# A change to a kernel

A Trainium2 kernel in raw Bass. Each change is traced through the code before it is run; then its result is given, and at the end why.

## The inputs

From the reference program:

~~~python
kernel_name = 'mk_adaln_d1_jaxref_r8_2bd802'
~~~

The reference program's inputs, by name, type and shape:

~~~text
L0_attn_x: float32 [8, 512, 128]
L0_attn_Wqkv: float32 [384, 128]
L0_attn_bqkv: float32 [384]
L0_attn_Wout: float32 [128, 128]
L0_attn_bout: float32 [128]
L0_attn_gamma: float32 [128]
L0_attn_beta: float32 [128]
L0_ffn_ln1_w: float32 [128]
L0_ffn_ln1_b: float32 [128]
L0_ffn_w_qkv: float32 [128, 384]
L0_ffn_w_proj: float32 [128, 128]
L0_ffn_ln2_w: float32 [128]
L0_ffn_ln2_b: float32 [128]
L0_ffn_gate_w: float32 [128, 8]
L0_ffn_gate_b: float32 [8]
L0_ffn_w1: float32 [8, 128, 512]
L0_ffn_w2: float32 [8, 512, 128]
L0_c: float32 [8, 128]
L0_wmod: float32 [128, 768]
~~~

## The kernel

This version passes the check below. Parts that the changes do not touch are left out, as marked.

~~~python
import concourse.bass as bass
from concourse import mybir
from contextlib import ExitStack
import math
F32 = mybir.dt.float32
BF16 = mybir.dt.bfloat16
I32 = mybir.dt.int32
U32 = mybir.dt.uint32
ALU = mybir.AluOpType
ACT = mybir.ActivationFunctionType
AX = mybir.AxisListType.X
P = 128
B = 8
L = 512
D = 128
H = 16
E = D // H
C = L // P
T = B * C
NE = 8
# ... lines 21 to 23 left out
G = 4
GH = H // G
VW = 32
S = H // 2
KR = 6 * E
HALF = P // 2
LN_EPS = 1e-5
FEAT_EPS = 1e-4
NM = 6
# ... lines 33 to 36 left out
LIN_HALF = [(p // GH) % 2 for p in range(H)]
LIN_SLOT = [GH * (p // (2 * GH)) + p % GH for p in range(H)]
# ... lines 39 to 53 left out
def adaln_kernel(nc, x, wqkv, bqkv, wout, bout, gamma, beta, ln1_w, ln1_b, w_qkv, w_proj,
# ... lines 55 to 58 left out
     k.gate_w, k.gate_b, k.w1, k.w2, k.c_in, k.wmod, k.consts, k.out) = (
        x, wqkv, bqkv, wout, bout, gamma, beta, ln1_w, ln1_b, w_qkv, w_proj, ln2_w, ln2_b,
        gate_w, gate_b, w1, w2, c_in, wmod, consts, out)
    top = ExitStack()
    with top:
        def sb(name, shape, dt=F32, ctx=top):
            return ctx.enter_context(nc.sbuf_tensor(name, shape, dt))
        k.bank = [top.enter_context(nc.psum_tensor(f"bank{i}", [P, 4 * P], F32)) for i in range(4)]
        k.pair = [top.enter_context(nc.psum_tensor(f"pair{i}", [P, 8 * P], F32)) for i in range(2)]
        k.bank += [k.pair[0][:, 0:512], k.pair[0][:, 512:1024], k.pair[1][:, 0:512], k.pair[1][:, 512:1024]]
        k.x_all = sb("x_all", [P, T * D])
# ... lines 70 to 74 left out
        k.ks = [sb(f"k_stack{i}", [P, S, L], BF16) for i in range(2)]
        k.vp = [sb(f"values{i}", [P, C, H, E + 1]) for i in range(2)]
# ... lines 77 to 79 left out
        first = [sum(sizes[0:i]) for i in range(len(sizes))]
        k.mod4, k.c_space, k.b_space, k.a_space = (arena[:, i:i + n] for i, n in zip(first, sizes))
        k.w1_all, k.w2_all = arena[:, 0:NE * HID], arena[:, NE * HID:2 * NE * HID]
        k.places = k.b_space[:, 0:T * D]
        k.gb_all = sb("gb_all", [P, B * D])
        k.G_OF, k.B_OF, k.CB_OF, k.SB_OF = 0, B * D, 2 * B * D, 3 * B * D
        k.cst = sb("cst", [P, C_ALL])
        k.ident = k.cst[:, C_ID:C_ID + P]
        k.causal = k.cst[:, C_CAUSAL:C_CAUSAL + P]
        k.den_row = sb("den_row", [P, 1])
        k.den_eps = sb("den_eps", [P, 1])
        k.hmask = k.cst[:, C_HMASK:C_HMASK + H]
        k.wlt = sb("wlt", [P, 3 * D])
        k.woutt = sb("woutt", [P, D])
        k.wsm = sb("wsm", [P, 3 * D])
        k.wproj = sb("wproj", [P, D])
        k.gatew = sb("gatew", [P, NE])
        k.bq2 = sb("bq2", [P, 4])
        k.lnw = sb("lnw", [P, 4])
        k.ca1t = sb("ca1t", [P, B])
        k.sat = sb("sat", [P, B])
        k.rows = sb("rows", [P, 2 * D])
        k.BV, k.BO = k.rows[:, 0:D], k.rows[:, D:2 * D]
        k.gateb = sb("gateb", [P, NE])
        k.spare = sb("spare", [P, 1])
        k.halfneg = sb("halfneg", [P, C])
        def tiles(ap, n):
            return ap.rearrange("p (c d) -> p c d", c=n)
        def rep(ap, n):
            return ap.unsqueeze(1).to_broadcast([P, n, ap.shape[1]])
        k.linear_dram = nc.dram_tensor("linear_parts", [B, 6, P, L], BF16).ap()
        k.softmax_dram = nc.dram_tensor("softmax_parts", [B, 6, P, L], BF16).ap()
        k.mod_dram = nc.dram_tensor("modulation", [5, B, D], F32).ap()
        k.rows_dram = nc.dram_tensor("token_rows", [T * P, 3 * D], F32).ap()
# ... lines 114 to 302 stand in the diff
    if isinstance(value, int) and value <= 0:
        return
    eng.wait_ge(sem, value)
def store_parts(sp, dst, parts, stored):
    sp.dma_start(dst.rearrange("z p l -> p z l"), parts[:]).then_inc(stored, 16)
STACK_LOADS = [(side, half, i) for i in range(3) for side in range(2) for half in range(2)]
N_STACK = len(STACK_LOADS) * 16
FIRST, REST = slice(0, S // 2), slice(S // 2, S)
def load_stack(sp, k, dram, u, b, side, half, i, loaded, slots=slice(0, S)):
    n, first = 3 - i, HALF * half + E * (0, 3, 5)[i]
    dst = (k.ks if side else k.qs)[u][first:first + E * n, slots].rearrange("p s l -> p (s l)")
    src = dram[b].rearrange("(z i) (h e s) l -> z h e i s l", z=2, h=2, e=E)[side, half][:, :, slots].rearrange(
        "e i s l -> e i (s l)")
    src = src[:, 0:n] if side else src[:, i:i + 1].to_broadcast([E, n, src.shape[2]])
    sp.dma_start(dst, src).then_inc(loaded, 16)
def carve(space):
    at = [0]
    names = "abcd"
    def piece(shape, dt=F32, parts=P):
        n = math.prod(shape) // (2 if dt is BF16 else 1)
        ap = space[0:parts, at[0]:at[0] + n]
        at[0] += n
        if dt is BF16:
            ap = ap.bitcast(BF16)
        axes = names[0:len(shape)]
        sizes = {axis: size for axis, size in zip(axes, shape)}
        return ap.rearrange("p (" + " ".join(axes) + ") -> p " + " ".join(axes), **sizes) if len(shape) > 1 else ap
    return piece
def attention(nc, k):
    with ExitStack() as ctx:
        def sem(name):
            return ctx.enter_context(nc.semaphore(name))
        qs, ks, vp = k.qs, k.ks, k.vp
        W = C * D
        NS = 2 * C
        NL = C * G // 2
        a, b, c = carve(k.a_space), carve(k.b_space), carve(k.c_space)
        a_st, a_mv, a_ve = a([C, 6]), a([C, 2]), a([C])
        a_rs, a_nb, a_nm = a([C]), a([C]), a([C])
# ... lines 342 to 347 stand in the diff
        den = b([2, H])
# ... lines 349 to 359 left out
        half, cen, sq, gy = d([D]), d([D]), d([D]), d([D])
# ... lines 361 to 363 left out
        rows_out = k.tiles(k.a_space[:, 5504 - 3 * D * C:], C)
# ... lines 365 to 370 stand in the diff
        a_s_nb, a_s_xn, a_s_tr, a_s_ht = sem("a_shift"), sem("a_normed"), sem("a_transposed"), sem("a_h_ready")
        a_s_pj, a_s_ex, a_s_rl, a_s_ph = sem("a_projected"), sem("a_exp"), sem("a_relu"), sem("a_features")
        a_s_p1, a_s_r1, a_s_p2, a_s_p3 = sem("a_part1"), sem("a_rest1"), sem("a_part2"), sem("a_part3")
        a_s_v, a_s_vc, a_s_kt, a_s_kc = sem("a_v"), sem("a_v_copied"), sem("a_k_transposed"), sem("a_k_copied")
        a_s_ps, s_first = sem("a_parts_stored"), sem("first_stacks")
        b_first_semaphore = s_first.num
        s_init, s_pad, s_vp = sem("b_init"), sem("b_states_cleared"), sem("b_values")
        s_at, s_am, s_sm, s_sp = sem("b_products"), sem("b_masked"), sem("b_state"), sem("b_state_masked")
        s_nm, s_nt, s_tr = sem("b_numerators"), sem("b_numerators_out"), sem("b_turned")
# ... lines 380 to 394 left out
        b_nm, b_tr, b_oy = k.bank[2], k.bank[3], k.bank[4]
# ... lines 396 to 402 left out
        def of(a, b):
# ... lines 404 to 410 left out
        def row(vector, b):
            return k.rep(k.mod4[:, vector + b * D:vector + (b + 1) * D], C)
# ... lines 413 to 444 left out
        with nc.Block() as block:
            @block.sync
            def _(sp):
# ... lines 448 to 464 left out
                def weights(e):
                    if e == 0:
                        sp.wait_ge(c_s_ps, 16 * B)
                        sp.wait_ge(c_s_v, B)
# ... lines 469 to 476 stand in the diff
                        sp.wait_ge(a_s_p3, 2 * a + 2)
# ... lines 478 to 488 stand in the diff
                    if s >= B - 1:
                        n = s - (B - 1)
                        sp.wait_ge(s_at, NL * (B - 1 + n))
# ... lines 492 to 498 left out
                for n in range(NB):
# ... lines 500 to 513 left out
                    if n >= G + LAG:
# ... lines 515 to 521 stand in the diff
                    pool.wait_ge(a_s_ve, a + 1)
                    wait(pool, a_s_xn, a)
                    pool.tensor_scalar(a_nm[:], a_mv[:, :, 0], -1.0, None, ALU.mult).then_inc(a_s_nm, 1)
                    pool.tensor_tensor(a_rs[:], a_ve[:], k.halfneg[:], ALU.pow).then_inc(a_s_rs, 1)
                    pool.wait_ge(a_s_nm, a + 1)
                    pool.wait_ge(a_s_rs, a + 1)
                    pool.tensor_tensor(a_nb[:], a_nm[:], a_rs[:], ALU.mult).then_inc(a_s_nb, 1)
                def a_last_part(a, z):
                    pool.wait_ge(a_s_p2, 2 * a + z + 1)
                    pool.tensor_tensor(a_parts[:, 3 * z + 2, :], a_r1[:, z, :], a_parts[:, 3 * z + 1, :],
                                       ALU.subtract).then_inc(a_s_p3, 1)
# ... lines 533 to 559 left out
                step = [0]
                def done(ins):
                    step[0] += 1
                    ins.then_inc(d_s_pl, 1)
                def after():
                    pool.wait_ge(d_s_pl, step[0])
# ... lines 566 to 574 left out
                def total(src):
                    w = D // 2
                    while w:
                        done(pool.tensor_tensor(half[:, 0:w], src[:, 0:w], src[:, w:2 * w], ALU.add))
                        after()
                        src, w = half, w // 2
                def row_rest(f):
                    row, gb = rows_out[:, f % C], k.gb_all[:, f // C * D:(f // C + 1) * D]
# ... lines 583 to 587 left out
                def rows_of(f):
# ... lines 589 to 600 left out
                    done(pool.tensor_scalar(ve[:], half[:, 0:1], 1.0 / D, LN_EPS, ALU.mult, ALU.add))
                    after()
                    done(pool.tensor_tensor(rs[:], ve[:], k.halfneg[:, 0:1], ALU.pow))
                    after()
                    wait(pool, d_s_fb, f - C + LAG + 1 if f >= C else 0)
# ... lines 606 to 613 stand in the diff
                    for d in range(NL):
                        if d == 0 and has(s + 1):
                            a_last_part(s + 1, 0)
# ... lines 617 to 623 left out
                            c_last_part(s - 3, 0)
# ... lines 625 to 630 stand in the diff
                                c_last_part(s - 3, 1)
# ... lines 632 to 667 left out
            def _(pe):
# ... lines 669 to 731 left out
                def a_turn(a):
                    pe.wait_ge(a_s_xn, a + 1)
                    wait(pe, c_s_r1, 2 * (a - 5) + 1)
                    for c in range(C):
                        last = pe.transpose(b_x[:, c * P:(c + 1) * P], a_xn[:, c * D:(c + 1) * D], k.ident)
# ... lines 737 to 742 stand in the diff
                    wait(pe, c_s_vc, a - 4)
                    pe.matmul(b_y[:], k.wlt[:, D:2 * D], a_ht[:], start=True, stop=True).then_inc(a_s_pj, 1)
                def a_value(a):
                    wait(pe, s_sp, a)
                    for c in range(C):
                        last = pe.matmul(b_z[:, c * P:(c + 1) * P], a_ht[:, c * P:(c + 1) * P], k.wlt[:, 2 * D:3 * D],
                                         start=True, stop=True)
                    last.then_inc(a_s_v, 1)
                def a_key_turn(a):
                    pe.wait_ge(a_s_ph, 2 * a + 2)
# ... lines 753 to 780 left out
                def max_scores(m, x, bank):
# ... lines 782 to 784 left out
                    qt, half, slot = x // 4, x % 2, 2 * g + x // 2 % 2
# ... lines 786 to 898 left out
                def step(n, kt):
# ... lines 900 to 937 left out
                    elif kt == 2 and n >= G:
# ... lines 939 to 949 stand in the diff
                            project((g - 5) // 2)
# ... lines 951 to 1004 left out
            def _(dve):
# ... lines 1006 to 1027 left out
                def output(q):
                    if q == 0:
                        dve.wait_ge(s_late, N_LATE)
                    dve.wait_ge(s_y, q + 1)
                    dve.tensor_tensor(tile(k.v_all, q // C, q % C), b_oy[:, 0:P], k.BO, ALU.add).then_inc(s_yc, 1)
                def stats(src, b, st, mv, ve, s_st, s_mv, s_ve, s_nb):
                    for c in range(C):
                        dve.bn_stats(st[:, c, :], tile(src, b, c)).then_inc(s_st, 1)
                    dve.wait_ge(s_st, C * (b + 1))
                    wait(dve, s_nb, b)
                    dve.memset(k.spare[:, 0:1], 0.0)
                    for c in range(C):
# ... lines 1040 to 1046 stand in the diff
                        dve.wait_ge(s_yc, C * (b + 1))
                    elif m == 1:
# ... lines 1049 to 1051 left out
                    stats((k.v_all, k.x_all, k.h_all)[m], b, c_st[:, m], c_mv[:, m], c_ve[:, m, :],
                          c_s_st[m], c_s_mv[m], c_s_ve[m], c_s_nb[m])
                def a_relu(a, z):
                    dve.wait_ge(a_s_ex, 2 * a + z + 1)
                    dve.tensor_scalar(feature(a, z), (b_x, b_y)[z][:], k.bq2[:, 2 + z:3 + z], FEAT_EPS,
                                      ALU.add, ALU.max).then_inc(a_s_rl, 1)
# ... lines 1058 to 1074 left out
                def maximum(m, x, bank):
                    qt, jj, half = x // 4, x // 2 % 2, x % 2
# ... lines 1077 to 1086 left out
                def add(f, bank):
# ... lines 1088 to 1105 left out
                def gate_bias(bank):
# ... lines 1107 to 1114 stand in the diff
                        if unit(g):
# ... lines 1116 to 1127 left out
                        if d == 2:
# ... lines 1129 to 1135 stand in the diff
                            if has(s + 2):
                                a_relu(s + 2, 0)
                            if has(s - 1):
                                c_stats(s - 1, 0)
                        if d == 5 and has(s + 2):
                            a_relu(s + 2, 1)
# ... lines 1142 to 1180 left out
                dve.tensor_tensor(logits, logits, k.tiles(b_s[1][:, 0:C * NE], C), ALU.add).then_inc(d_s_lo, 1)
            @block.scalar
            def _(act):
                def numerators_out(q):
                    act.wait_ge(s_nm, 2 * q + 2)
                    wait(act, s_tr, q - 1)
                    act.activation(nt[:, q % 2, :], b_nm[:], ACT.Identity, bias=k.den_eps[:]).then_inc(s_nt, 1)
                def output_out(q):
                    act.wait_ge(s_ot, q + 1)
# ... lines 1190 to 1195 stand in the diff
                def a_normed(a):
                    act.wait_ge(a_s_nb, a + 1)
                    wait(act, a_s_tr, a)
                    for c in range(C):
                        last = act.activation(a_xn[:, c * D:(c + 1) * D], tile(k.x_all, a, c), ACT.Identity,
                                              bias=a_nb[:, c:c + 1], scale=a_rs[:, c:c + 1])
# ... lines 1202 to 1207 stand in the diff
                    act.wait_ge(a_s_pj, 2 * a + z + 1)
                    act.activation(a_ex[:, z, :], (b_x, b_y)[z][:], ACT.Exp, bias=k.bq2[:, z:z + 1]).then_inc(a_s_ex, 1)
                def a_first_part(a, z):
                    act.wait_ge(a_s_ph, 2 * a + z + 1)
                    wait(act, a_s_ps, 16 * a)
                    act.activation(a_parts[:, 3 * z, :], feature(a, z), ACT.Copy).then_inc(a_s_p1, 1)
                def a_second_part(a, z):
                    act.wait_ge(a_s_r1, 2 * a + z + 1)
                    act.activation(a_parts[:, 3 * z + 1, :], a_r1[:, z, :], ACT.Copy).then_inc(a_s_p2, 1)
                def a_key_out(a):
                    act.wait_ge(a_s_kt, a + 1)
                    act.activation(h_of(a), k.tiles(b_y[:], C), ACT.Copy).then_inc(a_s_kc, 1)
                def c_normed(b, m):
# ... lines 1221 to 1225 left out
                    for c in range(C):
                        last = act.activation((c_xn if m == 2 else c_t)[:, c * D:(c + 1) * D],
                                              tile((k.v_all, k.x_all, k.h_all)[m], b, c), ACT.Identity,
                                              bias=c_nb[:, m, c:c + 1], scale=c_rs[:, m, c:c + 1])
# ... lines 1230 to 1246 left out
                def probs(n, kt, i):
                    x, half = i // 2, 1 - i % 2
# ... lines 1249 to 1275 left out
                def late_piece(n, kt, i):
# ... lines 1277 to 1298 left out
                    elif i == 3 and n == 3 and kt == 0:
# ... lines 1300 to 1305 stand in the diff
                        if d % 2 == 0 and chunk((g - 2) // 2):
# ... lines 1307 to 1320 left out
                                c_second_part(s - 3, 0)
# ... lines 1322 to 1327 stand in the diff
                        if d == 4:
                            if has(s + 2):
                                a_exp(s + 2, 0)
                                a_exp(s + 2, 1)
# ... lines 1332 to 1380 left out
def route(nc, k):
    with ExitStack() as ctx:
        def sb(name, shape, dt=F32):
            return ctx.enter_context(nc.sbuf_tensor(name, shape, dt))
        def sem(name):
            return ctx.enter_context(nc.semaphore(name))
# ... lines 1387 to 1395 left out
        row = sb("f_row", [P, T, NE])
# ... lines 1397 to 1411 left out
        xin = [(k.v_all if i < in_v else k.x_all)[:, i % in_v * 3 * D:(i % in_v + 1) * 3 * D] for i in range(XIN)]
        piece = carve(k.b_space[:, T * D:])
        xt = [piece([P]) for i in range(R4)]
        w1c = [k.h_all[:, i * HID:(i + 1) * HID] for i in range(R4)]
        hid = [k.fq_all[:, i * HC * P:(i + 1) * HC * P] for i in range(R4)]
# ... lines 1417 to 1425 stand in the diff
        b_t = [k.bank[2 * R3 + i] for i in range(2)]
        s_oh, s_pr, s_v, s_id = sem("f_onehot_ready"), sem("f_products"), sem("f_vector_step"), sem("f_ids_ready")
# ... lines 1428 to 1430 left out
        FIRST = k.cst[:, C_FIRST:C_FIRST + NE]
# ... lines 1432 to 1443 left out
        with nc.Block() as block:
            @block.vector
            def _(dve):
                step = [0]
                def done(ins):
                    step[0] += 1
                    ins.then_inc(s_v, 1)
                def after():
                    dve.wait_ge(s_v, step[0])
# ... lines 1453 to 1534 left out
            def _(act):
                act.wait_ge(s_in, 1)
                act.activation(ids[:, :, 0, :], inside, ACT.Copy, scale=ROW).then_inc(s_id, 1)
                def weights(j):
                    e = expert_of(act, j)
                    wait(act, s_up, j - R4 + 1)
                    act.activation(w1c[j % R4], k.w1_all[:, bass.ds(e * HID, HID)], ACT.Copy).then_inc(s_w1, 1)
                def hidden(j):
                    act.wait_ge(s_up, j + 1)
                    wait(act, s_dn, j - R4 + 1)
                    act.activation(hid[j % R4], b_up[j % R3][:], ACT.Gelu_apprx_tanh).then_inc(s_g, 1)
                act.wait_ge(k.s_w, 16 * 2 * NE)
                act.wait_ge(s_ex, 1)
                for j in range(R4 - 1):
                    weights(j)
                for j in range(MT):
                    hidden(j)
                    if j + R4 - 1 < MT:
                        weights(j + R4 - 1)
            @block.gpsimd
            def _(pool):
                pool.tensor_tensor(later[:], k.cst[:, C_BEFORE:C_BEFORE + P], k.cst[:, C_ONES:C_ONES + P], ALU.subtract
                                   ).then_inc(s_mk, 1)
                pool.memset(mask[:], 1.0).then_inc(s_mk, 1)
                pool.wait_ge(s_mk, 2)
                pool.memset(mask[:, :, 0:1], 0.0).then_inc(s_mk, 1)
                out_rows = k.out.rearrange("b l d -> (b l) d")
                def rows_at(numbers, j):
                    return bass.IndirectOffsetOnAxis(ap=numbers[:, j:j + 1], axis=0)
                def gather(j):
                    wait(pool, s_yo, j - XIN + 1)
                    pool.indirect_dma_start(xin[j % XIN], None, k.rows_dram, rows_at(fetch_u, j),
                                            bounds_check=T * P - 1, oob_is_err=False).then_inc(s_tr[j % XIN], 16)
                def scatter(j):
                    pool.wait_ge(s_yo, j + 1)
                    pool.indirect_dma_start(out_rows, rows_at(token_u, j), yo[j], None,
                                            bounds_check=T * P - 1, oob_is_err=False).then_inc(s_sc, 16)
                for i in range(C):
                    pool.wait_ge(k.s_rs[i], 16 * (T // C))
                pool.wait_ge(s_fu, 1)
                for j in range(FIRST_GATHERS):
                    gather(j)
                pool.wait_ge(s_tu, 1)
                for j in range(MT):
                    scatter(j)
                    if j + FIRST_GATHERS < MT:
                        gather(j + FIRST_GATHERS)
                pool.wait_ge(s_sc, 16 * MT)
# ... lines 1583 to 1648 left out
def kernel(**inputs):
# ... lines 1650 to 1655 left out
    for name, a in [(n, inputs[n]) for n in _INS] + [("consts", constants())]:
        a = _np.ascontiguousarray(a)
        arrays[f"in_{name}_dram"] = a
        args.append(nc.dram_tensor(f"in_{name}_dram", a.shape, _mybir.dt.from_np(a.dtype), kind="ExternalInput").ap())
# ... lines 1660 to 1663 left out
~~~

## The check

Each version is built for the chip and then run in the instruction-level simulator with its race detector on. The run must end, and the outputs must be finite and agree with the reference within bounds. A version can fail by a data race, a semaphore race, a deadlock, NaN or inf, wrong values, a read of memory that it has not written, or a refusal by the build. The simulator fills memory that was never written with NaN and refuses most reads of bytes that still belong to an earlier tile. The race detector takes semaphore waits and drains, with what follows from them, as order. Queue order serves between TensorE's matmuls and transposes, except in the row-tile case below; on another engine it does not order a compute instruction's write after an earlier compute instruction's read, whatever the distance. It also counts as data races, when nothing orders them, two engines on one PSUM bank and 32-partition quadrant, reads included; two matmuls from different row tiles of one tiling mode into one bank and quadrant; and two Pool instructions in which different Q7 cores both read or both write the same 16 partitions, the cores being counted from each operand's start partition. A wait on an engine's compute instruction covers its earlier compute instructions. Most reads of SBUF or PSUM bytes last written under another tensor's name are refused, padding included.

## Change 1, to the kernel above

~~~diff
--- before.py
+++ after.py
@@ -114,189 +114,34 @@
         k.tiles, k.rep = tiles, rep
         k.s_w = top.enter_context(nc.semaphore("experts_weights_in"))
         k.s_rs = [top.enter_context(nc.semaphore(f"rows_stored{i}")) for i in range(C)]
-        setup_phase(nc, k)
+        k.s_sc = top.enter_context(nc.semaphore("results_stored"))
         attention(nc, k)
         route(nc, k)
-def setup_phase(nc, k):
-    with ExitStack() as ctx:
-        piece = carve(k.a_space)
-        def sb(name, shape):
-            return piece(shape[1:], parts=shape[0])
-        def sem(name):
-            return ctx.enter_context(nc.semaphore(name))
-        wl_raw = sb("wl_raw", [P, 3, D])
-        wo_raw = sb("wo_raw", [P, D])
-        wo_pos = sb("wo_pos", [P, D])
-        bv_raw = sb("bv_raw", [P, D])
-        ws_raw = sb("ws_raw", [P, 3 * D])
-        c_raw = sb("c_raw", [B, D])
-        c_exp = sb("c_exp", [B, D])
-        c_rec = sb("c_rec", [B, D])
-        c_silu = sb("c_silu", [B, D])
-        ct = sb("ct", [P, B])
-        wm = sb("wm", [P, NM * D])
-        gamma_r = sb("gamma_r", [B, D])
-        beta_r = sb("beta_r", [B, D])
-        sgn = sb("sgn", [B, 2, D])
-        mag = sb("mag", [B, 2, D])
-        mrow = sb("mrow", [B, 5, D])
-        s_c = sem("conditioning_in")
-        s_w = sem("weights_in")
-        s_x = sem("x_in")
-        s_v = sem("vector_step")
-        s_e = sem("silu_exp")
-        s_t = sem("transposed")
-        s_m = sem("modulation_ready")
-        s_mr = sem("modulation_rows")
-        s_md = sem("modulation_stored")
-        k.setup_semaphores = range(s_c.num, s_md.num + 1)
-        def row(ap, p, n):
-            return ap.rearrange("(o d) -> o d", o=1).to_broadcast([p, n])
-        loads = [
-            (ws_raw[:], k.w_qkv),
-            (wo_raw[:], k.wout),
-            (bv_raw[:], row(k.bqkv[2 * D:3 * D], P, D)),
-            (gamma_r[:], row(k.gamma, B, D)),
-            (beta_r[:], row(k.beta, B, D)),
-        ]
-        for z in range(2):
-            for half in range(2):
-                rows_of = k.wqkv[z * D:(z + 1) * D, :].rearrange("(s h e) d -> h e s d", h=2, e=E)
-                bias_of = k.bqkv[z * D:(z + 1) * D].rearrange("(s h e o) -> h e s o", h=2, e=E, o=1)
-                loads.append((wl_raw[64 * half:64 * half + 64, z, :], rows_of[half]))
-                loads.append((k.bq2[64 * half:64 * half + 64, z:z + 1], bias_of[half]))
-        for p in range(0, H, GH):
-            vrows = k.wqkv[2 * D:3 * D, :].rearrange("(j h e) d -> h j e d", h=2, e=E)
-            loads.append((wl_raw[E * p:E * (p + GH), 2, :], vrows[LIN_HALF[p], LIN_SLOT[p]:LIN_SLOT[p] + GH]))
-        NL = len(loads)
-        with nc.Block() as block:
-            @block.sync
-            def _(sp):
-                for dst, src in ((c_raw[:], k.c_in), (k.cst[:], k.consts), (wm[:], k.wmod)):
-                    sp.dma_start(dst, src).then_inc(s_c, 16)
-                xv = k.x.rearrange("b (c p) d -> p (b c) d", p=P)
-                for i in range(4):
-                    sp.dma_start(k.tiles(k.x_all[:], T)[:, i * C * 2:(i + 1) * C * 2, :],
-                                 xv[:, i * C * 2:(i + 1) * C * 2, :]).then_inc(s_x, 16)
-                with nc.allow_non_contiguous_dma("columns of biases"):
-                    for dst, src in loads:
-                        sp.dma_start(dst, src).then_inc(s_w, 16)
-                sp.wait_ge(s_mr, 5)
-                sp.dma_start(k.mod_dram.rearrange("i b d -> b i d"), mrow[:]).then_inc(s_md, 16)
-                sp.wait_ge(s_x, 64)
-                sp.wait_ge(s_md, 16)
-            @block.gpsimd
-            def _(pool):
-                pool.memset(k.halfneg[:], -0.5)
-                for u in range(2):
-                    pool.memset(k.vp[u][:], 1.0)
-                for u in range(2):
-                    pool.memset(k.ks[u][:], 1.0)
-            @block.scalar
-            def _(act):
-                act.wait_ge(s_c, 48)
-                act.activation(c_exp[:], c_raw[:], ACT.Exp, scale=-1.0).then_inc(s_e, 1)
-                act.wait_ge(s_m, 2)
-                act.activation(mrow[:, 2, :], k.bank[3][0:B, 2 * D:3 * D], ACT.Copy, bias=1.0).then_inc(s_mr, 1)
-                act.activation(mrow[:, 3, :], k.bank[3][0:B, D:2 * D], ACT.Copy).then_inc(s_mr, 1)
-            @block.tensor
-            def _(pe):
-                pe.wait_ge(s_v, SILU)
-                pe.transpose(k.bank[1][:, 0:B], c_silu[:], k.ident[0:B, 0:B]).then_inc(s_t, 1)
-                pe.wait_ge(s_v, CT)
-                for j in range(2):
-                    last = pe.matmul(k.bank[2][:, j * B:(j + 1) * B], wm[:, j * D:(j + 1) * D], ct[:],
-                                     start=True, stop=True)
-                last.then_inc(s_m, 1)
-                pe.matmul(k.bank[3][0:B, :], ct[:], wm[:, 2 * D:NM * D], start=True, stop=True).then_inc(s_m, 1)
-                pe.wait_ge(s_w, 16 * NL)
-                for z in range(3):
-                    pe.transpose(k.bank[0][:, z * P:(z + 1) * P], wl_raw[:, z, :], k.ident).then_inc(s_t, 1)
-                pe.wait_ge(s_v, WO)
-                pe.transpose(k.bank[0][:, 3 * P:4 * P], wo_pos[:], k.ident).then_inc(s_t, 1)
-            @block.vector
-            def _(dve):
-                step = [0]
-                def done(ins):
-                    step[0] += 1
-                    ins.then_inc(s_v, 1)
-                def after():
-                    dve.wait_ge(s_v, step[0])
-                dve.wait_ge(s_e, 1)
-                done(dve.tensor_scalar(c_exp[:], c_exp[:], 1.0, None, ALU.add))
-                after()
-                done(dve.reciprocal(c_rec[:], c_exp[:]))
-                after()
-                done(dve.tensor_tensor(c_silu[:], c_raw[:], c_rec[:], ALU.mult))
-                assert step[0] == SILU
-                dve.wait_ge(s_t, 1)
-                done(dve.tensor_copy(ct[:], k.bank[1][:, 0:B]))
-                assert step[0] == CT
-                dve.wait_ge(s_m, 1)
-                done(dve.tensor_copy(k.sat[:], k.bank[2][:, 0:B]))
-                done(dve.tensor_scalar(k.ca1t[:], k.bank[2][:, B:2 * B], 1.0, None, ALU.add))
-                dve.wait_ge(s_m, 2)
-                dve.wait_ge(s_mr, 2)
-                mods = k.bank[3][0:B, :]
-                gates = mods.rearrange("p (i d) -> p i d", i=4)[:, 0:4:3, :]
-                done(dve.tensor_scalar(sgn[:], gates, 0.0, 2.0, ALU.is_ge, ALU.mult))
-                after()
-                done(dve.tensor_scalar(sgn[:], sgn[:], -1.0, None, ALU.add))
-                after()
-                done(dve.tensor_tensor(mag[:], gates, sgn[:], ALU.mult))
-                after()
-                done(dve.tensor_scalar(mag[:], mag[:], 0.25, None, ALU.max))
-                after()
-                dve.tensor_tensor(mrow[:, 4, :], mag[:, 1], sgn[:, 1], ALU.mult).then_inc(s_mr, 1)
-                done(dve.tensor_tensor(mag[:, 0], mag[:, 0], sgn[:, 0], ALU.mult))
-                after()
-                dve.wait_ge(s_w, 16 * NL)
-                for half in range(2):
-                    for dst, src in ((wo_pos[:], wo_raw[:]), (k.BV, bv_raw[:])):
-                        done(dve.tensor_copy(
-                            dst.rearrange("p (a h f) -> p a h f", a=2, h=2)[:, :, half, :].rearrange("p a (j e) -> p a j e", e=E),
-                            src.rearrange("p (a j h e) -> p a j h e", a=2, h=2, e=E)[:, :, :, half, :]))
-                assert step[0] == WO
-                dve.tensor_tensor(mrow[:, 0, :], mag[:, 0], gamma_r[:], ALU.mult).then_inc(s_mr, 1)
-                dve.tensor_tensor(mrow[:, 1, :], mag[:, 0], beta_r[:], ALU.mult).then_inc(s_mr, 1)
-                for z in range(2):
-                    for half in range(2):
-                        done(dve.tensor_copy(
-                            k.wsm[:, z * D + 64 * half:z * D + 64 * half + 64].rearrange("p (e s) -> p s e", e=E),
-                            ws_raw[:, z * D:(z + 1) * D].rearrange("p (s h e) -> p s h e", h=2, e=E)[:, :, half, :]))
-                for half in range(2):
-                    done(dve.tensor_copy(
-                        k.wsm[:, 2 * D:3 * D].rearrange("p (g h j e) -> p g h j e", g=G, h=2, e=E)[:, :, half],
-                        ws_raw[:, 2 * D:3 * D].rearrange("p (g j h e) -> p g j h e", g=G, h=2, e=E)[:, :, :, half, :]))
-                done(dve.tensor_scalar(k.bq2[:, 2:4], k.bq2[:, 0:2], FEAT_EPS, None, ALU.add))
-                done(dve.reduce_sum(k.den_row[:], k.ident[:, E::VW], AX))
-                after()
-                done(dve.tensor_scalar(k.den_eps[:], k.den_row[:], FEAT_EPS * E ** 0.5, None, ALU.mult))
-                dve.wait_ge(s_t, 5)
-                done(dve.tensor_copy(k.wlt[:], k.bank[0][:, 0:3 * P]))
-                done(dve.tensor_copy(k.woutt[:], k.bank[0][:, 3 * P:4 * P]))
-                after()
-SILU, CT, WO = 3, 4, 15
+SILU, CT, PROJECT, WO, SETUP = 3, 4, 12, 15, 26
 N_LATE_LOADS = 17
-def late_loads(nc, sp, k, sem):
+def late_loads(nc, sp, k, sem, stored):
     def row(ap, n):
         return ap.rearrange("(o d) -> o d", o=1).to_broadcast([P, n])
     loads = [
         (k.BO, row(k.bout, D)),
         (k.gatew[:], k.gate_w),
         (k.gateb[:], row(k.gate_b, NE)),
-        (k.mod4[:].rearrange("p (o f) -> p o f", o=1),
-         k.mod_dram[0:4].rearrange("(o i) b d -> o (i b d)", o=1).unsqueeze(0).to_broadcast([P, 1, 4 * B * D])),
-        (k.gb_all[:].rearrange("p (o f) -> p o f", o=1),
-         k.mod_dram[4:5].rearrange("o b d -> o (b d)").unsqueeze(0).to_broadcast([P, 1, B * D])),
     ]
     for i, v in enumerate((k.ln1_w, k.ln1_b, k.ln2_w, k.ln2_b)):
         loads.append((k.lnw[:, i:i + 1], v.rearrange("(d o) -> d o", o=1)))
     prow = k.w_proj.rearrange("(j h e) d -> h j e d", h=2, e=E)
     for q in range(0, H, 2):
         loads.append((k.wproj[E * q:E * (q + 2), :], prow[SOFT_HALF[q], SOFT_SLOT[q]:SOFT_SLOT[q] + 2]))
+    loads += [
+        (k.mod4[:].rearrange("p (o f) -> p o f", o=1),
+         k.mod_dram[0:4].rearrange("(o i) b d -> o (i b d)", o=1).unsqueeze(0).to_broadcast([P, 1, 4 * B * D])),
+        (k.gb_all[:].rearrange("p (o f) -> p o f", o=1),
+         k.mod_dram[4:5].rearrange("o b d -> o (b d)").unsqueeze(0).to_broadcast([P, 1, B * D])),
+    ]
     with nc.allow_non_contiguous_dma("columns of gains and shifts"):
-        for dst, src in loads:
+        for n, (dst, src) in enumerate(loads):
+            if n == len(loads) - 2:
+                sp.wait_ge(stored, 16)
             sp.dma_start(dst, src).then_inc(sem, 16)
     assert len(loads) == N_LATE_LOADS
 def wait(eng, sem, value):
@@ -342,6 +187,12 @@
         a_xn, a_ht, a_fk = a([W]), a([L]), a([L])
         a_ex, a_r1 = a([2, L]), a([2, L])
         a_parts = a([6, L], BF16)
+        raw = carve(k.c_space)
+        wl_raw, wo_raw, wo_pos, bv_raw = raw([3, D]), raw([D]), raw([D]), raw([D])
+        ws_raw, wm, ct = raw([3 * D]), raw([NM * D]), raw([B])
+        c_raw, c_exp, c_rec, c_silu = (raw([D], parts=B) for i in range(4))
+        gamma_r, beta_r = raw([D], parts=B), raw([D], parts=B)
+        sgn, mag, mrow = raw([2, D], parts=B), raw([2, D], parts=B), raw([5, D], parts=B)
         spad = [b([C - 1, H * VW]) for i in range(2)]
         nt = b([2, G * P])
         b_am = b([2, 2, GH, P])
@@ -365,6 +216,11 @@
         h = k.h_tiles
         d_nt = k.fq_all[:].rearrange("p (u g q) -> p u g q", u=2, g=G)
         pt = k.places.rearrange("p (r x h f) -> p r x h f", r=2, x=2, h=2)
+        w_s_c, w_s_k, w_s_l, w_s_b, w_s_s = (sem("conditioning_in"), sem("constants_in"), sem("linear_weights_in"),
+                                             sem("value_weights_in"), sem("softmax_weights_in"))
+        w_s_x = [sem("x0_in"), sem("x1_in"), sem("x_in")]
+        w_s_v, w_s_e, w_s_t, w_s_m = sem("vector_step"), sem("silu_exp"), sem("transposed"), sem("modulation_ready")
+        w_s_mr, w_s_md, w_s_f = sem("modulation_rows"), sem("modulation_stored"), sem("filled")
         s_late = sem("late_loads")
         a_s_st, a_s_mv, a_s_ve, a_s_rs = sem("a_stats"), sem("a_means"), sem("a_variances"), sem("a_rstd")
         a_s_nm = sem("a_mean_turned")
@@ -469,8 +325,30 @@
                     sp.dma_start(k.w1_all[:, e * HID:(e + 1) * HID], k.w1[e]).then_inc(k.s_w, 16)
                     sp.dma_start(k.w2_all[:, e * HID:(e + 1) * HID].rearrange("p (c d) -> p c d", c=HC),
                                  k.w2[e].rearrange("(c p) d -> p c d", p=P)).then_inc(k.s_w, 16)
-                sp.sem_clear(k.setup_semaphores)
-                late_loads(nc, sp, k, s_late)
+                def row(ap, p, n):
+                    return ap.rearrange("(o d) -> o d", o=1).to_broadcast([p, n])
+                xv = k.x.rearrange("b (c p) d -> p (b c) d", p=P)
+                def x_in(first, n, loaded):
+                    sp.dma_start(k.tiles(k.x_all[:], T)[:, first * C:(first + n) * C, :],
+                                 xv[:, first * C:(first + n) * C, :]).then_inc(loaded, 16)
+                sp.dma_start(c_raw, k.c_in).then_inc(w_s_c, 16)
+                x_in(0, 1, w_s_x[0])
+                sp.dma_start(k.cst[:], k.consts).then_inc(w_s_k, 16)
+                sp.dma_start(wm, k.wmod).then_inc(w_s_k, 16)
+                for p in range(0, H, GH):
+                    vrows = k.wqkv[2 * D:3 * D, :].rearrange("(j h e) d -> h j e d", h=2, e=E)
+                    sp.dma_start(wl_raw[E * p:E * (p + GH), 2, :],
+                                 vrows[LIN_HALF[p], LIN_SLOT[p]:LIN_SLOT[p] + GH]).then_inc(w_s_b, 16)
+                sp.dma_start(bv_raw, row(k.bqkv[2 * D:3 * D], P, D)).then_inc(w_s_b, 16)
+                x_in(1, 1, w_s_x[1])
+                sp.dma_start(wo_raw, k.wout).then_inc(w_s_s, 16)
+                sp.dma_start(gamma_r, row(k.gamma, B, D)).then_inc(w_s_s, 16)
+                sp.dma_start(beta_r, row(k.beta, B, D)).then_inc(w_s_s, 16)
+                sp.dma_start(ws_raw, k.w_qkv).then_inc(w_s_s, 16)
+                for i in range(2, B, 2):
+                    x_in(i, 2, w_s_x[2])
+                sp.wait_ge(w_s_mr, 5)
+                sp.dma_start(k.mod_dram.rearrange("i b d -> b i d"), mrow).then_inc(w_s_md, 16)
                 for s in STEPS:
                     a, b = s + 1, s - 3
                     if has(a):
@@ -478,11 +356,14 @@
                         store_parts(sp, k.linear_dram[a], a_parts, a_s_ps)
                         sp.wait_ge(a_s_ps, 16 * (a + 1))
                         wait(sp, s_at, NL * (a - 1))
+                        if a < 2:
+                            sp.wait_ge(w_s_f, 4 + a)
                         if a == 0:
                             for load in STACK_LOADS:
                                 load_stack(sp, k, k.linear_dram, 0, 0, *load, s_first, FIRST)
                             for load in STACK_LOADS:
                                 load_stack(sp, k, k.linear_dram, 0, 0, *load, k.s_stk[0], REST)
+                            late_loads(nc, sp, k, s_late, w_s_md)
                         else:
                             for load in STACK_LOADS:
                                 load_stack(sp, k, k.linear_dram, a % 2, a, *load, k.s_stk[a % 2])
@@ -515,7 +396,7 @@
                         store(n - G - LAG)
                 for f in range(END - LAG, T):
                     store(f)
-                sp.sem_clear(range(s_late.num, b_first_semaphore))
+                sp.sem_clear(range(w_s_c.num, b_first_semaphore))
             @block.gpsimd
             def _(pool):
                 def a_rstd(a):
@@ -606,8 +487,13 @@
                     wait(pool, k.s_rs[f % C], 16 * (f // C))
                     pool.tensor_scalar(rows_out[:, f % C, 0:D], cen[:], rs[:], None, ALU.mult).then_inc(d_s_xn, 1)
                     row_rest(f)
-                for i in range(2):
-                    pool.memset(spad[i][:], 0.0).then_inc(s_pad, 1)
+                def filled(u):
+                    pool.memset(k.ks[u][:], 1.0).then_inc(w_s_f, 1)
+                    pool.memset(spad[u][:], 0.0).then_inc(s_pad, 1)
+                pool.memset(k.halfneg[:], -0.5).then_inc(w_s_f, 1)
+                for u in range(2):
+                    pool.memset(k.vp[u][:], 1.0).then_inc(w_s_f, 1)
+                pool.wait_ge(w_s_f, 1)
                 for s in STEPS:
                     if s == -1:
                         pool.wait_ge(s_late, N_LATE)
@@ -625,6 +511,8 @@
                         if d == 3:
                             if has(s + 3):
                                 a_rstd(s + 3)
+                            if s < -1:
+                                filled(s + 3)
                             if has(s - 2):
                                 c_rstd(s - 2, 2)
                             if has(s - 3):
@@ -737,6 +625,8 @@
                     last.then_inc(a_s_tr, 1)
                 def a_query(a):
                     pe.wait_ge(a_s_ht, a + 1)
+                    if a == 0:
+                        pe.wait_ge(w_s_v, PROJECT)
                     pe.matmul(b_x[:], k.wlt[:, 0:D], a_ht[:], start=True, stop=True).then_inc(a_s_pj, 1)
                 def a_key(a):
                     wait(pe, a_s_kc, a)
@@ -939,11 +829,32 @@
                         d_turn_back(n - G, bank)
                     elif kt == 3 and n >= G:
                         d_project(n - G, bank)
-                pe.wait_ge(s_init, 1)
-                pe.wait_ge(s_pad, 2)
+                pe.wait_ge(w_s_v, SILU)
+                pe.wait_ge(w_s_k, 32)
+                pe.transpose(k.bank[1][:, 0:B], c_silu, k.ident[0:B, 0:B]).then_inc(w_s_t, 1)
+                pe.wait_ge(w_s_l, 16 * 8)
+                pe.wait_ge(w_s_b, 16 * 5)
+                for z in range(3):
+                    pe.transpose(k.bank[0][:, z * P:(z + 1) * P], wl_raw[:, z, :], k.ident).then_inc(w_s_t, 1)
+                pe.wait_ge(w_s_v, CT)
+                for j in range(2):
+                    last = pe.matmul(k.bank[2][:, j * B:(j + 1) * B], wm[:, j * D:(j + 1) * D], ct,
+                                     start=True, stop=True)
+                last.then_inc(w_s_m, 1)
                 for s in STEPS:
                     for d in range(NL):
                         g = s * NL + d
+                        if s == -2 and d == 2:
+                            pe.matmul(k.bank[3][0:B, :], ct, wm[:, 2 * D:NM * D], start=True, stop=True
+                                      ).then_inc(w_s_m, 1)
+                        if s == -2 and d == 5:
+                            pe.wait_ge(w_s_v, WO)
+                            pe.transpose(k.bank[0][:, 3 * P:4 * P], wo_pos, k.ident).then_inc(w_s_t, 1)
+                        if s == -1 and d == NL - 1:
+                            pe.wait_ge(w_s_v, SETUP)
+                            pe.wait_ge(w_s_mr, 5)
+                            pe.wait_ge(s_init, 1)
+                            pe.wait_ge(s_pad, 2)
                         if d % 2 == 0 and chunk((g - 4) // 2):
                             turn_back((g - 4) // 2)
                         if d % 2 == 1 and chunk((g - 5) // 2):
@@ -1040,7 +951,82 @@
                         dve.bn_aggr(mv[:, c, :], st[:, c, :]).then_inc(s_mv, 1)
                     dve.wait_ge(s_mv, C * (b + 1))
                     dve.tensor_scalar(ve, mv[:, :, 1], LN_EPS, None, ALU.add).then_inc(s_ve, 1)
+                step = [0]
+                def done(ins):
+                    step[0] += 1
+                    ins.then_inc(w_s_v, 1)
+                def after():
+                    dve.wait_ge(w_s_v, step[0])
+                def silu():
+                    dve.wait_ge(w_s_e, 1)
+                    done(dve.tensor_scalar(c_exp, c_exp, 1.0, None, ALU.add))
+                    after()
+                    done(dve.reciprocal(c_rec, c_exp))
+                    after()
+                    done(dve.tensor_tensor(c_silu, c_raw, c_rec, ALU.mult))
+                    assert step[0] == SILU
+                    dve.wait_ge(w_s_t, 1)
+                    done(dve.tensor_copy(ct, k.bank[1][:, 0:B]))
+                    assert step[0] == CT
+                def positions(dst, src, half):
+                    done(dve.tensor_copy(
+                        dst.rearrange("p (a h f) -> p a h f", a=2, h=2)[:, :, half, :].rearrange("p a (j e) -> p a j e", e=E),
+                        src.rearrange("p (a j h e) -> p a j h e", a=2, h=2, e=E)[:, :, :, half, :]))
+                def projection_weights():
+                    dve.wait_ge(w_s_t, 4)
+                    done(dve.tensor_copy(k.wlt[:], k.bank[0][:, 0:3 * P]))
+                    dve.wait_ge(w_s_l, 16 * 8)
+                    done(dve.tensor_scalar(k.bq2[:, 2:4], k.bq2[:, 0:2], FEAT_EPS, None, ALU.add))
+                    dve.wait_ge(w_s_b, 16 * 5)
+                    for half in range(2):
+                        positions(k.BV, bv_raw, half)
+                    dve.wait_ge(w_s_m, 1)
+                    done(dve.tensor_copy(k.sat[:], k.bank[2][:, 0:B]))
+                    done(dve.tensor_scalar(k.ca1t[:], k.bank[2][:, B:2 * B], 1.0, None, ALU.add))
+                    dve.wait_ge(w_s_k, 32)
+                    done(dve.reduce_sum(k.den_row[:], k.ident[:, E::VW], AX))
+                    after()
+                    done(dve.tensor_scalar(k.den_eps[:], k.den_row[:], FEAT_EPS * E ** 0.5, None, ALU.mult))
+                    after()
+                    assert step[0] == PROJECT
+                    dve.memset(b_nm[:], 0.0).then_inc(s_init, 1)
+                def modulations():
+                    dve.wait_ge(w_s_m, 2)
+                    dve.wait_ge(w_s_mr, 2)
+                    mods = k.bank[3][0:B, :]
+                    gates = mods.rearrange("p (i d) -> p i d", i=4)[:, 0:4:3, :]
+                    done(dve.tensor_scalar(sgn, gates, 0.0, 2.0, ALU.is_ge, ALU.mult))
+                    dve.wait_ge(w_s_s, 16 * 4)
+                    for half in range(2):
+                        positions(wo_pos, wo_raw, half)
+                    after()
+                    done(dve.tensor_scalar(sgn, sgn, -1.0, None, ALU.add))
+                    after()
+                    done(dve.tensor_tensor(mag, gates, sgn, ALU.mult))
+                    after()
+                    done(dve.tensor_scalar(mag, mag, 0.25, None, ALU.max))
+                    after()
+                    dve.tensor_tensor(mrow[:, 4, :], mag[:, 1], sgn[:, 1], ALU.mult).then_inc(w_s_mr, 1)
+                    done(dve.tensor_tensor(mag[:, 0], mag[:, 0], sgn[:, 0], ALU.mult))
+                    after()
+                    dve.tensor_tensor(mrow[:, 0, :], mag[:, 0], gamma_r, ALU.mult).then_inc(w_s_mr, 1)
+                    dve.tensor_tensor(mrow[:, 1, :], mag[:, 0], beta_r, ALU.mult).then_inc(w_s_mr, 1)
+                    for z in range(2):
+                        for half in range(2):
+                            done(dve.tensor_copy(
+                                k.wsm[:, z * D + 64 * half:z * D + 64 * half + 64].rearrange("p (e s) -> p s e", e=E),
+                                ws_raw[:, z * D:(z + 1) * D].rearrange("p (s h e) -> p s h e", h=2, e=E)[:, :, half, :]))
+                    for half in range(2):
+                        done(dve.tensor_copy(
+                            k.wsm[:, 2 * D:3 * D].rearrange("p (g h j e) -> p g h j e", g=G, h=2, e=E)[:, :, half],
+                            ws_raw[:, 2 * D:3 * D].rearrange("p (g j h e) -> p g j h e", g=G, h=2, e=E)[:, :, :, half, :]))
+                    assert step[0] == SETUP - 1, step[0]
+                def output_weights():
+                    dve.wait_ge(w_s_t, 5)
+                    done(dve.tensor_copy(k.woutt[:], k.bank[0][:, 3 * P:4 * P]))
+                    assert step[0] == SETUP
                 def a_stats(a):
+                    dve.wait_ge(w_s_x[min(a, 2)], 16 if a < 2 else 16 * 3)
                     stats(k.x_all, a, a_st, a_mv, a_ve[:], a_s_st, a_s_mv, a_s_ve, a_s_nb)
                 def c_stats(b, m):
                     if m == 0:
@@ -1107,8 +1093,6 @@
                     dve.wait_ge(d_s_gp, 1)
                     dve.tensor_tensor(h[:, LAG:T + LAG, D:HS], k.rep(bank[:, 0:NE], T), k.rep(k.gateb[:], T), ALU.add
                                       ).then_inc(d_s_gb, 1)
-                dve.memset(b_nm[:], 0.0).then_inc(s_init, 1)
-                dve.wait_ge(s_pad, 2)
                 for s in STEPS:
                     for d in range(NL):
                         g = s * NL + d
@@ -1129,7 +1113,16 @@
                             if has(s + 3):
                                 a_stats(s + 3)
                             if has(s + 1):
+                                if s == -1:
+                                    dve.wait_ge(s_pad, 2)
                                 state_masked(s + 1)
+                        if s == -3 and d == 3:
+                            silu()
+                            projection_weights()
+                        if s == -2 and d == 3:
+                            modulations()
+                        if s == -2 and d == 7:
+                            output_weights()
                         if d == 3 and has(s - 2):
                             c_stats(s - 2, 2)
                         if d == 4:
@@ -1190,6 +1183,8 @@
                     act.activation(ot[:, q % 2, :], b_oy[:, 0:P], ACT.Copy).then_inc(s_oc, 1)
                 def values(b):
                     act.wait_ge(a_s_vc, b + 1)
+                    if b == 0:
+                        act.wait_ge(w_s_f, 3)
                     wait(act, s_nm, NL * (b - 1))
                     act.activation(vp[b % 2][:, :, :, 0:E], of(k.v_all, b).rearrange("p (c h e) -> p c h e", c=C, h=H),
                                    ACT.Copy).then_inc(s_vp, 1)
@@ -1202,6 +1197,8 @@
                     last.then_inc(a_s_xn, 1)
                 def a_h_out(a):
                     act.wait_ge(a_s_tr, a + 1)
+                    if a == 0:
+                        act.wait_ge(w_s_v, PROJECT)
                     act.activation(a_ht[:], b_x[:], ACT.Identity, bias=k.sat[:, a:a + 1], scale=k.ca1t[:, a:a + 1]
                                    ).then_inc(a_s_ht, 1)
                 def a_exp(a, z):
@@ -1300,6 +1297,15 @@
                         c_second_part(LATE[1], 0)
                     elif i == 3 and n == 3 and kt == 1:
                         c_second_part(LATE[1], 1)
+                with nc.allow_non_contiguous_dma("columns of biases"):
+                    for z in range(2):
+                        for half in range(2):
+                            rows_of = k.wqkv[z * D:(z + 1) * D, :].rearrange("(s h e) d -> h e s d", h=2, e=E)
+                            bias_of = k.bqkv[z * D:(z + 1) * D].rearrange("(s h e o) -> h e s o", h=2, e=E, o=1)
+                            act.dma_start(wl_raw[64 * half:64 * half + 64, z, :], rows_of[half]).then_inc(w_s_l, 16)
+                            act.dma_start(k.bq2[64 * half:64 * half + 64, z:z + 1], bias_of[half]).then_inc(w_s_l, 16)
+                act.wait_ge(w_s_c, 16)
+                act.activation(c_exp, c_raw, ACT.Exp, scale=-1.0).then_inc(w_s_e, 1)
                 for s in STEPS:
                     for d in range(NL):
                         g = s * NL + d
@@ -1322,6 +1328,11 @@
                         if d == 2:
                             if has(s + 2):
                                 a_h_out(s + 2)
+                            if s == -2:
+                                act.wait_ge(w_s_m, 2)
+                                act.activation(mrow[:, 2, :], k.bank[3][0:B, 2 * D:3 * D], ACT.Copy, bias=1.0
+                                               ).then_inc(w_s_mr, 1)
+                                act.activation(mrow[:, 3, :], k.bank[3][0:B, D:2 * D], ACT.Copy).then_inc(w_s_mr, 1)
                             if has(s - 3):
                                 c_values_out(s - 3)
                                 c_second_part(s - 3, 1)
@@ -1417,9 +1428,10 @@
         gated = [piece([D]) for i in range(R3)]
         yo = [(k.places if i < T else k.gb_all)[:, i % T * D:(i % T + 1) * D] for i in range(MT)]
         s_tr = [sem(f"g_tile_in{i}") for i in range(XIN)]
-        s_t, s_xt, s_w1, s_up, s_g, s_dn, s_gt, s_yo, s_sc = (
+        s_sc = k.s_sc
+        s_t, s_xt, s_w1, s_up, s_g, s_dn, s_gt, s_yo = (
             sem("g_transposed"), sem("g_xt_ready"), sem("g_w1_ready"), sem("g_up_products"), sem("g_hidden_ready"),
-            sem("g_down_products"), sem("g_gated"), sem("g_tile_out"), sem("g_tile_stored"))
+            sem("g_down_products"), sem("g_gated"), sem("g_tile_out"))
         s_ex, s_fu, s_tu = sem("f_experts_known"), sem("f_fetch_known"), sem("f_tokens_known")
         b_up = [k.bank[i] for i in range(R3)]
         b_dn = [k.bank[R3 + i] for i in range(R3)]
~~~

### Trace

1. Hunks in order.
- Top level: `setup_phase` goes and `k.s_sc` is added. `late_loads` gains `stored`, puts the two `mod_dram` loads last and waits before them.
- Attention buffers: setup pieces are carved from `k.c_space`. New semaphores `w_s_*` are declared just before `s_late`.
- Sync: the setup DMAs come first, then `wait_ge(w_s_mr, 5)` and the modulation store. Inside STEPS there is a `w_s_f` wait, and `late_loads` moves into the `a == 0` branch. The final clear starts at `w_s_c`.
- Pool: `halfneg` and `vp` fills come before the steps. `filled(u)` (`ks`, `spad`) runs at d 3 of the two earliest steps.
- PE: bank 0 to 3 setup work before and inside the steps, with gates in `a_query` and at s=-1, d=7.
- DVE: `silu`, `projection_weights`, `modulations`, `output_weights`, a `w_s_x` wait in `a_stats`, and a `s_pad` wait at s=-1.
- ACT: eight weight loads, `c_exp`, gates in `values` and `a_h_out`, and the `mrow` copies at s=-2.
- Route: `s_sc` comes from `k`.

2. DVE counter. `silu` gives 3, then `ct` gives 4. `projection_weights` adds wlt 5, bq2 6, BV 7 and 8, sat 9, ca1t 10, den_row 11, den_eps 12, which is PROJECT. `modulations`: sgn 13, `wo_pos` 14 and 15 (WO), sgn 16, mag 17 and 18, mag·sgn 19, wsm 20 to 25 (SETUP - 1). `output_weights` gives 26. The asserts hold.

3. DMA counts. `w_s_l` gets 2·2·2 = 8 transfers, 128. `w_s_b` gets 4 + 1 = 5, 80. `w_s_k` gets 2, 32. `w_s_s` gets wo, gamma, beta, ws: 64. `w_s_x[2]` gets i = 2, 4, 6: 48. Every wait asks for the full total, which the Trainium skill's DMA page requires before data may be taken as landed.

4. Does the early PE work collide in PSUM? `bank[1]` is read by DVE at count 4. `bank[2]` is read at counts 9 and 10, and `after()` precedes `dve.memset(b_nm[:], 0.0)`. In `bank[0]` the columns up to 3P are read at count 5, and PE waits for WO = 15 before writing the fourth block. `bank[3]` is read by ACT first and then by DVE behind `wait_ge(w_s_mr, 2)`. At s=-1, d=7 PE waits for SETUP and `w_s_mr` 5. Whether PE touches banks 0 to 4 between these points lies in lines left out. The printed pairs are ordered.

5. Who fills what before it is read? `halfneg`: Pool waits for `w_s_f` 1. `vp`: ACT waits for 3 in `values(0)`. `ks[0]` makes 4 and `ks[1]` makes 5, and sync waits for `4 + a`. `spad`: DVE waits for `s_pad` 2 at s=-1, and Pool supplies both at s=-3 and s=-2. `x_all` is behind `w_s_x`; `sat` and `ca1t` are behind `wait_ge(w_s_v, PROJECT)`. These close.

6. Raw pieces in `c_space`: 768 + 384 + 768 + 8 + 512 + 256 + 512 + 640 = 3848 floats. The size of `c_space` is left out. The first printed later writer is `c_stats(0, 0)` at s=1, after `output(0)` has waited for `s_late`; that count includes the loads issued after `w_s_md` 16, so the store has finished reading `mrow`.

7. Do the setup waits form a cycle? Sync blocks on `w_s_mr` 5 before STEPS. Two increments come from ACT at s=-2, d=2, after `w_s_m` 2. Three come from DVE at s=-2, d=3. The x loads and weight loads were issued earlier, and nothing printed in s=-3 or s=-2 needs sync again. The store then goes out, and sync enters its steps.

8. Where does sync now issue the late loads? At s=-3 and s=-2, `a` is -2 and -1, so `has(a)` is presumably false. At s=-1, a=0, and the order is:
- `sp.wait_ge(a_s_p3, 2 * a + 2)`, which means 2;
- `store_parts`, then the wait for `a_s_ps` 16;
- `sp.wait_ge(w_s_f, 4)`;
- the stack loads;
- `late_loads(nc, sp, k, s_late, w_s_md)`.

None of the 17 `s_late` increments can exist before `a_s_p3` reaches 2. Before the change, `late_loads` ran ahead of the step loop and depended on no step.

9. Who raises `a_s_p3`? The printed increment is in `a_last_part`, on Pool: `pool.tensor_tensor(a_parts[:, 3 * z + 2, :], ...).then_inc(a_s_p3, 1)`. For image 0 both z=0 and z=1 are needed. The printed call is `if d == 0 and has(s + 1): a_last_part(s + 1, 0)`, which for image 0 is s=-1, d=0.

10. What stands in front of that call on Pool? The hunk keeps, unchanged:
`for s in STEPS:` / `if s == -1:` / `pool.wait_ge(s_late, N_LATE)`.
By the line numbers the next line is `for d in range(NL):`, and then the `a_last_part` test. So at s=-1 Pool must see `s_late` at 17 transfers before d=0, hence before `a_last_part(0, 0)`. At s=-2 the same call would need image -1.

11. Could another path break this? The z=1 call is in lines left out, but the z=0 call alone decides it: without `a_last_part(0, 0)`, `a_s_p3` reaches at most 1 from image 0. Image 1's parts come at s=0, later on the same Pool stream. `s_late` is raised only through `late_loads`, whose one printed call is in the `a == 0` branch. The cycle is closed: Pool waits for `s_late`, which needs sync past `a_s_p3` 2, which needs Pool past its wait. It does not depend on timing.

12. Rest of the engines in that state. ACT and DVE can finish image 0's first and second parts. PE reaches its gate at s=-1, d=7, and SETUP, `w_s_mr` 5, `s_init` and `s_pad` 2 are all met. Later work on PE needs the stacks, which sync never loads, and everything stops behind the two waits.

13. Remaining places. The clear `range(w_s_c.num, b_first_semaphore)` and the reuse of numbers by `route` rest on an allocator that is not printed, and they are never reached. `s_sc` moving to `k` keeps the same increments and waits.

14. Weighing. Counts, bank order and fills close where printed. The certain fault is the circular wait between Pool's untouched `wait_ge(s_late, N_LATE)` at s=-1 and the moved `late_loads`, met early and on every schedule. No printed race comes before it. The forecast is a hang.

Verdict before the run: it deadlocks (chance of passing: 3 in 100).

### Result

The version deadlocked.

~~~text
DeadlockException: Deadlock detected!
simulate(): machine quiescent with 22 timeline(s) still parked — deadlock:
  Core 0: SP waits for PL, PL waits for SP.
  Core 0: SP is stuck at I-72 (DMACopy, kernel.py:152): a_part3 (Sem140) is 0 and must be >= 2. PL I-587 (TensorTensor, kernel.py:412) would add 1, but comes 1 instruction after I-586, where PL is stuck; 15 more instructions would add to it.
  Core 0: PL is s
~~~

## Trying a fix

Steps 8, 10 and 11 found it: SP's I-72 needs `a_part3` at 2 and sees 0; PL stands at I-586, directly before I-587. PL's own line is cut. The late loads must precede `STEPS`; Pool's wait may protect left-out reads.

~~~diff
--- before.py
+++ after.py
@@ -350,4 +350,5 @@
                 sp.wait_ge(w_s_mr, 5)
                 sp.dma_start(k.mod_dram.rearrange("i b d -> b i d"), mrow).then_inc(w_s_md, 16)
+                late_loads(nc, sp, k, s_late, w_s_md)
                 for s in STEPS:
                     a, b = s + 1, s - 3
@@ -364,5 +365,4 @@
                             for load in STACK_LOADS:
                                 load_stack(sp, k, k.linear_dram, 0, 0, *load, k.s_stk[0], REST)
-                            late_loads(nc, sp, k, s_late, w_s_md)
                         else:
                             for load in STACK_LOADS:
~~~

SP got past `w_s_mr` 5 in the failed run, so the store and all 17 loads can now be issued without `a_s_p3`. Pool's wait then ends and `a_last_part(0, 0)` runs. Counts stay, and `w_s_md` still orders the store before the two `mod_dram` loads. The remaining risk is a fault the hang hid: bank use in left-out lines, the unseen size of `c_space`, or semaphore numbers in `route`. A pass is more likely than not. Chance of passing: 77 in 100.

The patched version read memory that it had not written, or went out of bounds.

~~~text
RuntimeError: Attempt to read data for sbuf tensor e_expert_i (id: 54) accessed memory that's uninitialized
~~~

### A second try, on top of the first

The first fault is gone: the run now reads `e_expert_i`, which likely belongs to the routing phase, before it is written. The message names neither engine nor line. ACT's `weights` stands behind `act.wait_ge(s_ex, 1)`, so a likely cause is a `route` semaphore that starts above 0 on a recycled number. Removing `setup_phase` shifted every number. `Sem140` is `a_s_p3`, 32 declarations after `w_s_c`; numbered in order, sync's last clear covers 108 to 145. `s_first` and all later ones keep their counts. Which numbers `route` gets is not printed. The repair must zero every attention semaphore after all engines finish and before release. A callback registered after the declarations does so; a wider clear inside sync could overtake engines still counting.

~~~diff
--- before.py
+++ after.py
@@ -176,6 +176,9 @@
 def attention(nc, k):
     with ExitStack() as ctx:
+        taken = []
         def sem(name):
-            return ctx.enter_context(nc.semaphore(name))
+            made = ctx.enter_context(nc.semaphore(name))
+            taken.append(made.num)
+            return made
         qs, ks, vp = k.qs, k.ks, k.vp
         W = C * D
@@ -299,4 +302,11 @@
             return slice(HALF * half, HALF * half + KR + extra)
         LATE = (B - 2, B - 1)
+        def zeroed():
+            with nc.Block() as closing:
+                @closing.sync
+                def _(sp):
+                    for n in taken:
+                        sp.sem_clear(range(n, n + 1))
+        ctx.callback(zeroed)
         with nc.Block() as block:
             @block.sync
~~~

Any number that `route` takes over from attention then starts at 0, and `k.s_w`, `k.s_rs` and `k.s_sc` keep their counts. The old kernel let DVE read `x_all` after only sync had waited for it, so the end of a block orders all engines. The risks are that the premature read has another origin, that a semaphore is made outside `sem`, or that the extra block needs something the build refuses. It is about even. Chance of passing: 50 in 100.

The patched version passed the check.

The run bears out that leftover counts fed the read (not run on a chip): beside the clears the patch adds only one more block end. Which semaphore it was stays a guess at left-out lines. The patch cures both faults. It gives up the loads' place in the `a == 0` branch and adds a block; sync's old clear is now spare. "Must precede `STEPS`" is false: ahead of the `a_s_p3` wait suffices. So is "shifted every number": `k.s_w` and `k.s_rs` precede `setup_phase(nc, k)`. "Must zero every attention semaphore" is too strong: only the numbers that `route` takes over need it, and the printed clears of the passing kernel leave out `s_first` and those after it.

## Why change 1 failed

The deciding rule comes from the code: in-order streams and two waits that need each other. A chip would be harmed too, since the Trainium skill's page "Debugging Trainium Hangs" names unsatisfiable semaphore waits as a cause of hangs (not run). In the passing kernel SP called the loads ahead of its loop.

Second rule: a recycled semaphore must start at zero, or a wait for at least a count can pass early. The old clears had sufficed.

The trace in hindsight. The forecast of a hang was right. Step 10 decided it, joining the unchanged Pool wait to the call after it; steps 8, 9 and 11 closed the cycle. Recounted: 17 late loads, 26 vector steps, 3848 floats of raw pieces, 5 `w_s_mr` increments.

The first result settles that SP passed its `w_s_mr` wait, as step 7 expected. Step 13 named the place of the second fault, the final clear and the reuse of numbers by `route`, and set it aside as never reached; the hang hid it. Steps 4, 6 and 13 rested partly on left-out lines. The patched version's pass bears out the bank order and the space total under this check, but the allocator itself stays unseen.

To carry over. When a group of loads moves behind a wait in one engine's step loop, find every wait on those loads' semaphore in the other streams, and check that none stands ahead of an instruction that the new gate needs, directly or through other waits. When semaphores are added or removed, check also that each number a later phase takes over has been cleared.
